# A change to a kernel

A Trainium2 kernel in raw Bass. Each change is traced through the code before it is run; then its result is given, and at the end why.

## The inputs

From the reference program:

~~~python
kernel_name = 'mk_macaron_d1_jaxref_r4_932f1e'
_drawn_inputs = setup_inputs
def setup_inputs(seed: int=0):
    np.random.seed(seed)
    _w = jnp.asarray
    def _L0_attn_setup():
        import jax, jax.numpy as jnp
        from jax import lax
        import numpy as np
        INPUT_DIM, STATE_DIM, CONV_K, EXPAND = (256, 16, 4, 2)
        INNER = INPUT_DIM * EXPAND
        BATCH, SEQ = (2, 512)
        key = jax.random.key(seed)
        ks = jax.random.split(key, 6)
        x = jax.random.normal(ks[0], (BATCH, SEQ, INPUT_DIM), jnp.float32)
        W_in = jax.random.normal(ks[1], (2 * INNER, INPUT_DIM), jnp.float32) * 0.02
        conv_w = jax.random.normal(ks[2], (INNER, 1, CONV_K), jnp.float32) * 0.1
        conv_b = jnp.zeros((INNER,), jnp.float32)
        A_log = jax.random.normal(ks[3], (INNER, STATE_DIM), jnp.float32)
        D = jnp.ones((INNER,), jnp.float32)
        W_out = jax.random.normal(ks[4], (INPUT_DIM, INNER), jnp.float32) * 0.02
        return {'x': x, 'W_in': W_in, 'conv_w': conv_w, 'conv_b': conv_b, 'A_log': A_log, 'D': D, 'W_out': W_out}
    _L0_attn_in = _L0_attn_setup()
    def _L0_ffn_setup():
        import jax, jax.numpy as jnp
        import numpy as np
        SINKHORN_ITERS = 8
        TEMPERATURE = 1.0
        EPS = 1e-06
        def sinkhorn(t):
            t = jnp.log(jnp.clip(t, EPS)) / TEMPERATURE
            for _ in range(SINKHORN_ITERS):
                t = t - jax.nn.logsumexp(t, axis=-2, keepdims=True)
                t = t - jax.nn.logsumexp(t, axis=-1, keepdims=True)
            return jnp.exp(t)
        key = jax.random.key(seed)
        k1, k2, k3 = jax.random.split(key, 3)
        B, N, D, E = (4, 1024, 256, 8)
        x = jax.random.normal(k1, (B, N, D), dtype=jnp.float32)
        gate_w = jax.random.normal(k2, (D, E), dtype=jnp.float32) * D ** (-0.5)
        experts = jax.random.normal(k3, (E, D, D), dtype=jnp.float32) * D ** (-0.5)
        return {'x': x, 'gate_w': gate_w, 'experts': experts}
    _L0_ffn_in = _L0_ffn_setup()
    _d = {'L0_attn_x': _L0_attn_in['x'], 'L0_attn_W_in': _L0_attn_in['W_in'], 'L0_attn_conv_w': _L0_attn_in['conv_w'], 'L0_attn_conv_b': _L0_attn_in['conv_b'], 'L0_attn_A_log': _L0_attn_in['A_log'], 'L0_attn_D': _L0_attn_in['D'], 'L0_attn_W_out': _L0_attn_in['W_out'], 'L0_ffn_gate_w': _L0_ffn_in['gate_w'], 'L0_ffn_experts': _L0_ffn_in['experts']}
    _x0 = _d['L0_attn_x']
    _d['L0_attn_x'] = jax.random.normal(jax.random.fold_in(jax.random.key(seed), 1), (8, 2048, 256), dtype=_x0.dtype)
    del _x0
    return _d
def setup_inputs(seed=0):
    import zlib
    import numpy as np
    out = dict(_drawn_inputs(seed))
    spreads = {'L0_attn_conv_b': (0.0, 0.1), 'L0_attn_D': (1.0, 0.592)}
    factors = {'L0_attn_A_log': 7.58}
    for name, (base, spread) in spreads.items():
        noise = np.random.default_rng([zlib.crc32(name.encode()), seed]).standard_normal(out[name].shape)
        drawn = base * np.exp(spread * noise) if base else spread * noise
        out[name] = jnp.asarray(drawn.astype(out[name].dtype))
    for name, factor in factors.items():
        out[name] = (out[name] * factor).astype(out[name].dtype)
    return out
~~~

## The kernel

This version passes the check below. Parts that the changes do not touch are left out, as marked.

~~~python
from contextlib import ExitStack
import numpy as np
import concourse.bass as bass
from concourse import mybir
ALU = mybir.AluOpType
ACT = mybir.ActivationFunctionType
F32 = mybir.dt.float32
BF16 = mybir.dt.bfloat16
I32 = mybir.dt.int32
U32 = mybir.dt.uint32
AX = mybir.AxisListType
P = 128
NB = 8
NT = 2048
D = 256
KD = D // P
T = NT // P
E = 8
M = NT // E
NH = M // P
SL = E * NH
R = NB * E
YR = E * (M + 1)
ITERS = 8
# ... lines 25 to 27 left out
KC = 4
CH = 512
C = NT // CH
LN_EPS = 1e-5
CLIP = 1e-6
# ... lines 33 to 36 left out
def constants(nc, g, w, ctx):
    def sb(name, shape, dt=F32):
        return ctx.enter_context(nc.sbuf_tensor(name, shape, dt))
    g.ident = sb("ident", [P, P])
    g.ones = sb("ones", [P, P])
# ... lines 42 to 55 left out
    g.passed_dve, g.passed_pool, g.passed_sp = (
        ctx.enter_context(nc.semaphore(n)) for n in ("passed_dve", "passed_pool", "passed_sp"))
    with ExitStack() as c2:
        zrow = c2.enter_context(nc.sbuf_tensor("zero_row", [E, D], F32))
        zeroed = c2.enter_context(nc.semaphore("zeroed"))
        loaded = ctx.enter_context(nc.semaphore("weights_loaded"))
        a_loaded = c2.enter_context(nc.semaphore("a_log_loaded"))
        a_exp = c2.enter_context(nc.semaphore("a_exp_done"))
        zero_stored = c2.enter_context(nc.semaphore("zero_rows_stored"))
        block = c2.enter_context(nc.Block())
        @block.gpsimd
        def _(pool):
            nc.gpsimd.memset(zrow[:], 0.0).then_inc(zeroed, 1)
            nc.gpsimd.memset(g.ident[:], 0.0).then_inc(zeroed, 1)
            nc.gpsimd.memset(g.ones[:], 1.0)
            pool.wait_ge(zeroed, 2)
            nc.gpsimd.affine_select(out=g.ident[:], in_=g.ident[:], compare_op=ALU.not_equal, fill=1.0,
                                    base=0, pattern=[[-1, P]], channel_multiplier=1)
            for out, pattern, base, mult in (
                (g.iota_col[:], [[1, P]], 0, 0),
                (g.rank_of[:], [[P, NH]], 1, 1),
                (g.expert_of[:], [[0, NB], [1, E]], 0, 0),
                (g.token_base[:], [[NT, NB]], 0, 0),
            ):
                nc.gpsimd.iota(out, pattern, base=base, channel_multiplier=mult,
                               allow_small_or_imprecise_dtypes=True)
        @block.sync
        def _(sp):
            sp.dma_start(g.neg_a[:], w.A_log.rearrange("(j p) n -> p j n", p=P)).then_inc(a_loaded, 16)
            sp.dma_start(g.gate_w[:], w.gate_w.rearrange("(k p) e -> p k e", p=P)).then_inc(loaded, 16)
            sp.dma_start(g.w_in[:], w.w_in_t.rearrange("(k p) c -> p k c", p=P)).then_inc(loaded, 16)
            sp.dma_start(g.w_out[:], w.w_out_t.rearrange("(j p) d -> p j d", p=P)).then_inc(loaded, 16)
            sp.dma_start(g.conv_w[:], w.conv_w.rearrange("(j p) k -> p j k", p=P)).then_inc(loaded, 16)
            sp.dma_start(g.conv_b[:], w.conv_b_t).then_inc(loaded, 16)
            sp.dma_start(g.skip[:], w.skip_t).then_inc(loaded, 16)
            sp.wait_ge(zeroed, 1)
            for table in g.routed:
                sp.dma_start(table[0:E, :], zrow[:]).then_inc(zero_stored, 16)
            sp.wait_ge(loaded, 6 * 16)
            sp.wait_ge(zero_stored, NB * 16)
        @block.scalar
        def _(act):
            act.wait_ge(a_loaded, 16)
            flat = g.neg_a[:].rearrange("p j n -> p (j n)")
            nc.scalar.activation(flat, flat, ACT.Exp).then_inc(a_exp, 1)
            act.wait_ge(a_exp, 1)
            nc.scalar.mul(flat, flat, -1.0)
def route(nc, g, x, tag):
# ... lines 104 to 124 stand in the diff
        return nc.alloc_semaphore(f"{name}_{tag}")
    U = 4
    NB4 = 4
    G2 = T // 2
    LAG = 2
    PARTS = 4
    TP = T // PARTS
    rows_ = [sb(f"rows{u}", [P, T, D]) for u in range(U)]
# ... lines 133 to 137 left out
    eps = sb("eps", [P, 1])
    wide = sb("wide_gate", [P, KD, 2 * R - E])
    logit_rows = sb("logit_rows", [R, NT])
    turned = [sb(f"turned{i}", [P, KD, 2, P]) for i in range(NB4)]
    ps_turn = [ctx.enter_context(nc.psum_tensor(f"ps_turn{i}_{tag}", [P, CH], F32)) for i in range(NB4)]
    ps_logit = [ctx.enter_context(nc.psum_tensor(f"ps_logit{i}_{tag}", [P, CH], F32)) for i in range(C)]
# ... lines 144 to 149 stand in the diff
    normed, turns_done, logits_done, rows_copied, logits_turned, scaled = (
        sem(n) for n in ("normed", "turns_done", "logits_done", "logit_rows_copied", "logits_turned", "logits_scaled"))
    turned_copied = [sem(n) for n in ("even_copied", "odd_copied")]
# ... lines 153 to 158 stand in the diff
            sp.dma_start(rows_[0][:, i * TP:(i + 1) * TP, :], x_in[0][:, i * TP:(i + 1) * TP, :]).then_inc(first_in[i], 16)
        for b in range(1, U):
            sp.dma_start(rows_[b][:], x_in[b]).then_inc(row_in[b], 16)
        for b in range(NB):
            sp.wait_ge(normed, (b + 1) * T)
            sp.dma_start(xn_out[b], rows_[b % U][:]).then_inc(row_out[b % U], 16)
            if b >= 1 and b - 1 + U < NB:
                sp.wait_ge(row_out[(b - 1) % U], ((b - 1) // U + 1) * 16)
# ... lines 167 to 172 stand in the diff
            dve.wait_ge(turns_done, b * G2 + i + 1)
            dve.wait_ge(logits_done, count(b * G2 + i - NB4 + 1))
            nc.vector.tensor_copy(turned[i % NB4][:].rearrange("p k t n -> p (k t n)"),
                                  ps_turn[i % NB4][:]).then_inc(turned_copied[0], 1)
        def scales(b):
            dve.wait_ge(std_done, b + 1)
            nc.vector.reciprocal(rstd[:, :, b], std[b % 2][:]).then_inc(rstd_done, 1)
            dve.wait_ge(rstd_done, b + 1)
# ... lines 181 to 186 stand in the diff
        for k in range(KD):
            nc.vector.scalar_tensor_tensor(wide[:, k, R - E:R], ps_turn[NB4 - 1][:, 0:E], -1.0 / D, g.gate_w[:, k, :],
                                           ALU.mult, ALU.add).then_inc(wide_set, 1)
        for b in range(NB):
            for t in range(T):
                if t == 0 or (b == 0 and t % TP == 0):
# ... lines 193 to 198 left out
                if t % 4 == 3:
                    copy(b, t // 4 * 2)
# ... lines 201 to 207 left out
        for c in range(0, C, 2):
            dve.wait_ge(logits_done, NB * G2 - G2 + 2 * c + 2)
            nc.vector.tensor_copy(logit_rows[:, c * CH:(c + 1) * CH], ps_logit[c][0:R, :]).then_inc(rows_copied, 1)
        flat = probs[:].rearrange("p t b e -> p (t b) e")
        scale = rstd[:].rearrange("p t b -> p (t b)")
        half = T * NB // 2
        for h in range(2):
            s = slice(h * half, (h + 1) * half)
            dve.wait_ge(logits_turned, (h + 1) * T // 2)
            nc.vector.tensor_tensor(flat[:, s, :], ps_turn[h][:].rearrange("p (q e) -> p q e", e=E),
# ... lines 218 to 224 stand in the diff
            act.wait_ge(turns_done, b * G2 + i + 1)
            act.wait_ge(logits_done, count(b * G2 + i - NB4 + 1))
            nc.scalar.copy(turned[i % NB4][:].rearrange("p k t n -> p (k t n)"),
                           ps_turn[i % NB4][:]).then_inc(turned_copied[1], 1)
        def deviation(b):
# ... lines 230 to 238 left out
        for b in range(NB):
            for i in range(1, G2, 2):
                copy(b, i)
# ... lines 242 to 244 left out
                    for t in range((i - 1) * 2, (i + 1) * 2):
                        normalise(b - 1, t)
        deviation(NB - 1)
        for c in range(1, C, 2):
            act.wait_ge(logits_done, NB * G2 - G2 + 2 * c + 2)
# ... lines 250 to 255 stand in the diff
            for t in (2 * i, 2 * i + 1):
                if t == 0 or (b == 0 and t % TP == 0):
                    pe.wait_ge(*landed(b, t))
            pe.wait_ge(turned_copied[i % 2], count(b * (G2 // 2) + i // 2 - NB4 // 2 + 1))
            if b == 0 and i == NB4 - 1:
                pe.wait_ge(wide_set, 1 + KD)
            for t in (2 * i, 2 * i + 1):
                for k in range(KD):
                    c = k * 2 + t % 2
                    mm = nc.tensor.transpose(ps_turn[i % NB4][:, c * P:(c + 1) * P],
                                             rows_[b % U][:, t, k * P:(k + 1) * P], g.ident[:])
            mm.then_inc(turns_done, 1)
        def logit(b, i):
# ... lines 269 to 271 left out
            first = R - E - b * E
            for k in range(KD):
                mm = nc.tensor.matmul(ps_logit[i // 2][0:R, i % 2 * 2 * P:(i % 2 + 1) * 2 * P], wide[:, k, first:first + R],
                                      turned[i % NB4][:, k, :, :].rearrange("p t n -> p (t n)"),
                                      start=(b == 0 and k == 0 and i % 2 == 0),
                                      stop=(b == NB - 1 and k == KD - 1 and i % 2 == 1))
            mm.then_inc(logits_done, 1)
        for k in range(KD):
            mm = nc.tensor.matmul(ps_turn[NB4 - 1][:, 0:E], g.ones[:], g.gate_w[:, k, :], start=(k == 0), stop=(k == KD - 1))
        mm.then_inc(summed, 1)
        for n in range(NB * G2 + LAG):
            if n < NB * G2:
                transpose(n // G2, n % G2)
            if n >= LAG:
                logit((n - LAG) // G2, (n - LAG) % G2)
        pe.wait_ge(rows_copied, C)
# ... lines 288 to 364 stand in the diff
    def sem(name):
        return nc.alloc_semaphore(f"{name}_{tag}")
# ... lines 367 to 372 stand in the diff
    ps_half = ctx.enter_context(nc.psum_tensor(f"ps_half_{tag}", [P, 2 * NH * P], F32))
    merged_v = [sb(f"merged_v{i}", [R, M]) for i in range(2)]
    merged_i = [sb(f"merged_i{i}", [R, M]) for i in range(2)]
    above, equal, swap, gap = (sb(n, [R, M]) for n in ("above", "equal", "swap", "gap"))
    half_turned, half_copied, mirrored, merge_step = (
        sem(n) for n in ("half_turned", "half_copied", "mirrored", "merge_step"))
# ... lines 379 to 389 left out
    ps_rank = ctx.enter_context(nc.psum_tensor(f"ps_rank_{tag}", [P, R * T], F32))
    ps_t = ctx.enter_context(nc.psum_tensor(f"ps_t_{tag}", [P, CH], F32))
    ps_v = ctx.enter_context(nc.psum_tensor(f"ps_v_{tag}", [P, CH], F32))
    maxed, indexed, replaced, idx_conv, moved, tok_copied, chain, gate_copied = (
        sem(n) for n in ("maxed", "indexed", "replaced", "idx_converted", "slots_turned",
                         "tokens_copied", "index_step", "gates_copied2"))
    part_built, part_used, merged = sem("part_built"), sem("part_used"), sem("merged")
    ps_mirror = ctx.enter_context(nc.psum_tensor(f"ps_mirror_{tag}", [P, 2 * M], F32))
    FINAL = (M.bit_length() - 1) % 2
    block = ctx.enter_context(nc.Block())
    @block.gpsimd
    def _(pool):
        nc.gpsimd.memset(mirror[:], 0.0).then_inc(mirror_made, 1)
        pool.wait_ge(mirror_made, 1)
        nc.gpsimd.affine_select(out=mirror[:], in_=mirror[:], compare_op=ALU.not_equal, fill=1.0,
                                base=1 - P, pattern=[[1, P]], channel_multiplier=1).then_inc(mirror_made, 1)
    @block.vector
    def _(dve):
        for k in range(M // 8):
            s = slice(8 * k, 8 * k + 8)
            if k:
                dve.wait_ge(replaced, k)
            nc.vector.max(vals[:, s], rows[:]).then_inc(maxed, 1)
            dve.wait_ge(maxed, k + 1)
            nc.vector.max_index(idx[:, s], vals[:, s], rows[:]).then_inc(indexed, 1)
            if k + 1 < M // 8:
# ... lines 416 to 421 stand in the diff
                dve.wait_ge(half_turned, 2 * NH)
                nc.vector.tensor_copy(half_t[q][h][:], ps_half[:, (q * NH + h) * P:(q * NH + h + 1) * P]).then_inc(half_copied, 1)
        n_merge = [0]
        def merge(*steps):
            for ins in steps:
                ins.then_inc(merge_step, 1)
            n_merge[0] += len(steps)
            dve.wait_ge(merge_step, n_merge[0])
        def exchange(xv, xi, yv, yi, high, low, shape):
            ab, eq, sw, gp = (shape(buf) for buf in (above, equal, swap, gap))
            steps = [nc.vector.tensor_tensor(ab, yv, xv, ALU.is_gt), nc.vector.tensor_tensor(eq, yv, xv, ALU.is_equal),
# ... lines 433 to 436 left out
            merge(*steps)
            merge(nc.vector.scalar_tensor_tensor(sw, gp, 0.0, eq, ALU.is_lt, ALU.mult))
            merge(nc.vector.tensor_tensor(sw, sw, ab, ALU.add))
            merge(nc.vector.tensor_tensor(gp, gp, sw, ALU.mult))
            steps = [nc.vector.tensor_tensor(high[1], xi, gp, ALU.add)]
            if low:
# ... lines 443 to 449 stand in the diff
        now, d = 0, M // 2
        while d:
            def pairs(buf, k):
                return buf[:].rearrange("r (a k d) -> r a k d", k=2, d=d)[:, :, k, :]
            v, i, v2, i2 = merged_v[now], merged_i[now], merged_v[1 - now], merged_i[1 - now]
# ... lines 455 to 468 left out
        flat = token_f[:].rearrange("p r h -> p (r h)")
        step(nc.vector.tensor_copy(token_i[:], flat))
        step(nc.vector.tensor_scalar(part_i[:], token_i[:], 4, None, ALU.logical_shift_right))
        step(nc.vector.tensor_scalar(tile_i[:], token_i[:], T - 1, None, ALU.bitwise_and))
        step(nc.vector.tensor_copy(part_f[:], part_i[:]))
        step(nc.vector.tensor_copy(tile_f[:], tile_i[:]))
        nc.vector.tensor_tensor(g.slot_token[:], token_f[:].rearrange("p (b e) h -> p b (e h)", b=NB),
                                g.token_base[:].unsqueeze(2).to_broadcast([P, NB, SL]), ALU.add)
        step(nc.vector.tensor_tensor(at_tile[:], tile_f[:].unsqueeze(2).to_broadcast([P, R * NH, T]),
                                     g.iota_col[:, 0:T].unsqueeze(1).to_broadcast([P, R * NH, T]),
                                     ALU.is_equal))
        step(nc.vector.tensor_tensor(at_tile[:].rearrange("p (r h) t -> p r h t", h=NH),
                                     at_tile[:].rearrange("p (r h) t -> p r h t", h=NH),
                                     g.rank_of[:].unsqueeze(1).unsqueeze(3).to_broadcast([P, R, NH, T]), ALU.mult))
        for i in range(R * NH // GQ):
            if i >= NU:
                dve.wait_ge(part_used, (i - NU + 1) * GQ)
            nc.vector.tensor_tensor(at_part[i % NU][:], part_f[:, i * GQ:(i + 1) * GQ].unsqueeze(2).to_broadcast([P, GQ, P]),
                                    g.iota_col[:].unsqueeze(1).to_broadcast([P, GQ, P]), ALU.is_equal
# ... lines 488 to 497 left out
    def _(act):
        act.wait_ge(moved, 2)
        nc.scalar.mul(g.slot_gate[:].rearrange("p b (e h) -> p (b e) h", h=NH),
                      ps_v[:, 0:R * NH].rearrange("p (h r) -> p r h", h=NH), 0.5).then_inc(gate_copied, 1)
    @block.tensor
    def _(pe):
        pe.wait_ge(mirror_made, 2)
        pe.wait_ge(idx_conv, 1)
        for q, src in enumerate((vals, idx_f)):
            for h in range(NH):
                nc.tensor.transpose(ps_half[:, (q * NH + h) * P:(q * NH + h + 1) * P], src[:, h * P:(h + 1) * P], g.ident[:]).then_inc(half_turned, 1)
        for q in range(2):
            for h in range(NH):
                pe.wait_ge(half_copied, q * NH + h + 1)
                first = q * M + (NH - 1 - h) * P
                mm = nc.tensor.matmul(ps_mirror[0:R, first:first + P], half_t[q][h][:, R:P], mirror[:],
                                      start=True, stop=True)
        mm.then_inc(mirrored, 1)
        pe.wait_ge(merged, 1)
        for src, dst in ((merged_i[FINAL], ps_t), (merged_v[FINAL], ps_v)):
            for h in range(NH):
                mm = nc.tensor.transpose(dst[:, h * R:(h + 1) * R], src[:, h * P:(h + 1) * P],
                                         g.ident[0:R, 0:R])
            mm.then_inc(moved, 1)
        for q in range(R * NH):
            row = q // NH
            pe.wait_ge(part_built, q // GQ + 1)
            nc.tensor.matmul(ps_rank[:, row * T:(row + 1) * T], at_part[q // GQ % NU][:, q % GQ, :], at_tile[:, q, :],
                             start=(q % NH == 0), stop=(q % NH == NH - 1)).then_inc(part_used, 1)
def mixer(nc, g, x, ctx):
    def sb(name, shape, dt=F32):
        return ctx.enter_context(nc.sbuf_tensor(name, shape, dt))
    def sem(name):
        return ctx.enter_context(nc.semaphore(name))
    def ps(name):
        return ctx.enter_context(nc.psum_tensor(name, [P, CH], F32))
    TH = T // 2
    NF, NC = 3, 4
    NS, NX, NY, NOUT = 6, 3, 2, 2
# ... lines 537 to 539 left out
    FILL, READ, PICK = FFN, FFN + 7, FFN - 0
# ... lines 541 to 549 left out
    SILU = {9: ((0,), 1), 25: ((), 2), 35: ((1,), None), 40: ((2,), 3), 58: ((3,), 4)}
# ... lines 551 to 577 left out
    ps_sum = [ps(f"ps_states{c}") for c in range(C)]
# ... lines 579 to 581 left out
    ps_rows = [ps(f"ps_rows{i}") for i in range(2)]
# ... lines 583 to 589 left out
        sem(n) for n in ("res_done", "res_copied", "res_gated", "xc_done", "soft_step", "soft_done", "drive_done"))
# ... lines 591 to 594 left out
    pick_turned, pick_copied, expert_done, routed_scaled = (
        sem(n) for n in ("pick_turned", "pick_copied", "expert_done", "routed_scaled"))
# ... lines 597 to 599 left out
    x_in = [sem(f"m_x_in{i}") for i in range(2)]
    x1_stored = [sem(f"x1_stored{i}") for i in range(2)]
    stats_done, moments_done, log_done, rstd_done, shift_done, normed, x1_turned, x1t_copied = (
        sem(n) for n in ("m_stats_done", "m_moments_done", "m_log_var_done", "m_rstd_done", "m_shift_done",
                         "m_normed", "x1_turned", "x1t_copied"))
# ... lines 605 to 639 left out
    def bank_user(branch, b, j, c):
# ... lines 641 to 644 left out
        copied = {"ssm": ssm_copied, "conv": conv_copied, "res": res_copied}
# ... lines 646 to 676 left out
    block = ctx.enter_context(nc.Block())
    @block.sync
    def _(sp):
        def load_expert(nb, e):
            sp.wait_ge(expert_done, count(nb * SL + (e - 2) * NH + NH if e >= 2 else nb * SL))
# ... lines 682 to 690 left out
        def store_x1(nb):
            for i in range(2):
                sp.wait_ge(x_in[i], (nb + 1) * 16)
                sp.dma_start(x2_v[bass.ds(nb, 1), :, i * TH:(i + 1) * TH, :].rearrange("a p t d -> p (a t) d"),
                             x1[:, i * TH:(i + 1) * TH, :]).then_inc(x1_stored[i], 16)
        def body(b, first, more, last):
            if first:
                for i in range(2):
                    sp.wait_ge(x_in[i], (b + 1) * 16)
# ... lines 700 to 710 left out
            if more:
                for i in range(2):
                    sp.wait_ge(x_in[i], (b + 2) * 16)
# ... lines 714 to 725 left out
    def _(pool):
# ... lines 727 to 749 left out
        def add_x(nb, i):
            pool.wait_ge(back_in[i], (nb + 1) * 16 * TH)
            pool.sem_inc(g.passed_pool, 1)
            nc.gpsimd.dma_start(out=x1[:, i * TH:(i + 1) * TH, :],
                                in_=x_v[bass.ds(nb, 1), :, i * TH:(i + 1) * TH, :].rearrange("a p t d -> p (a t) d"),
                                accum_op=ALU.add).then_inc(x_in[i], 16)
        def add_result(b, i):
            if i == 0:
                for half in range(2):
                    pool.wait_ge(x1_stored[half], (b + 1) * 16)
            pool.wait_ge(out_copied, b * G2 + (i + 1) * 1)
            pool.sem_inc(g.passed_pool, 1)
            nc.gpsimd.dma_start(out=x2_v[bass.ds(b, 1), :, 2 * i:2 * i + 2, :].rearrange("a p t d -> p (a t) d"),
                                in_=rows_out[i % NOUT][:], accum_op=ALU.add).then_inc(x2_added[i % NOUT], 16)
        def add_step(b, j):
            pool.wait_ge(soft_done, b * J + j + 1)
            pool.sem_inc(g.passed_pool, 1)
            nc.gpsimd.dma_start(out=delta[j % 2][:], in_=xc_now[j], accum_op=ALU.add).then_inc(step_added[j % 2], 16)
# ... lines 768 to 807 left out
    def _(dve):
# ... lines 809 to 818 left out
        def measure(nb, t):
            if t % TH == 0:
                dve.wait_ge(x_in[t // TH], (nb + 1) * 16)
# ... lines 822 to 827 left out
        def scales(nb, i):
            half = slice(i * TH, (i + 1) * TH)
# ... lines 830 to 833 left out
        def gate(b, j):
# ... lines 835 to 837 left out
            for c in range(C):
                s = slice(c * CH, (c + 1) * CH)
                nc.vector.tensor_tensor(gate_of[j][:, s], ps_sum[c][:], gate_of[j][:, s], ALU.mult).then_inc(gated, 1)
# ... lines 841 to 852 left out
        def body(b, first, more, last):
# ... lines 854 to 857 left out
            for j in range(J):
                for n in range(N):
# ... lines 860 to 863 left out
                    nc.vector.tensor_tensor_scan(state[held(q)][:], state[held(q)][:], drive[j % 2][:], 0.0,
                                                 ALU.mult, ALU.add).then_inc(state_ready, 1)
# ... lines 866 to 901 left out
    def _(act):
        def read_bank(nb, s):
            act.wait_ge(pick_turned, nb * SL + min(s + 1, SL))
            act.wait_ge(expert_done, nb * SL + s)
# ... lines 906 to 914 left out
        def deviation(nb, i):
            half = slice(i * TH, (i + 1) * TH)
            act.wait_ge(moments_done, nb * T + (i + 1) * TH)
            act.wait_ge(normed, count((nb - 1) * T + (i + 1) * TH))
            nc.scalar.activation(rstd[:, half], moments[:, half, 1], ACT.Ln, bias=eps[:, 0:1]).then_inc(log_done, 1)
            act.wait_ge(log_done, 2 * nb + i + 1)
            nc.scalar.activation(rstd[:, half], rstd[:, half], ACT.Exp, scale=-0.5).then_inc(rstd_done, 1)
# ... lines 922 to 927 left out
        def copy_turned(nb, i):
            act.wait_ge(x1_turned, nb * G2 + i + 1)
            nc.scalar.copy(x1t[:].rearrange("p k (n t) -> p t k n", t=T)[:, 2 * i:2 * i + 2],
                           ps_rows[i % 2][:].rearrange("p (t k n) -> p t k n", t=2, k=KD)).then_inc(x1t_copied, 1)
        def copy_ssm(b, j, c):
# ... lines 933 to 936 left out
            nc.scalar.copy(conv_in[:, KC - 1 + c * CH:KC - 1 + (c + 1) * CH], ps_proj[c % 2][:]).then_inc(ssm_copied, 1)
        def copy_conv(b, j, c):
# ... lines 939 to 942 left out
            nc.scalar.copy(delta[j % 2][:, c * CH:(c + 1) * CH], ps_proj[c % 2][:]).then_inc(conv_copied, 1)
# ... lines 944 to 949 left out
        def begin_sum(b, j):
            act.wait_ge(*pair_landed(b, j * (N // 2)))
            for c in range(C):
                act.wait_ge(sum_opened, (b * J + j - 1) * C + c + 1)
                nc.scalar.copy(ps_sum[c][:], state[held(j * N + 1)][:, c * CH:(c + 1) * CH]).then_inc(sum_begun, 1)
        def copy_res(b, j, c):
# ... lines 956 to 959 left out
            nc.scalar.copy(gate_of[j][:, c * CH:(c + 1) * CH], ps_proj[c % 2][:]).then_inc(res_copied, 1)
# ... lines 961 to 991 left out
        def body(b, first, more, last):
            for j in range(J):
                for n in range(N):
# ... lines 995 to 1025 left out
                    gates, unit = SILU.get(q, ((), None))
# ... lines 1027 to 1038 left out
        for s in range(SL + 1):
            if s < SL:
                act.wait_ge(pick_turned, s + 1)
                act.wait_ge(expert_done, count(s - 1))
                nc.scalar.copy(picked_t[s % 2][:].rearrange("p k n -> p (k n)"), ps_sum[s % 2][:, 0:KD * P]
                               ).then_inc(pick_copied, 1)
            if s:
                act.wait_ge(expert_done, s)
# ... lines 1047 to 1058 left out
        for branch, _, unit, c in opening:
# ... lines 1060 to 1070 left out
    def _(pe):
        def fill_bank(nb, s):
# ... lines 1073 to 1077 left out
            if s:
                e = (s - 1) // NH
                pe.wait_ge(expert_in[e % 2], (nb * (E // 2) + e // 2 + 1) * 16)
                for k in range(KD):
                    mm = nc.tensor.matmul(ps_rows[0][:, CH - D:CH], picked_t[(s - 1) % 2][:, k, :], expert[e % 2][:, k, :],
                                          start=(k == 0), stop=(k == KD - 1))
                mm.then_inc(expert_done, 1)
            if s < SL:
                full = [len([v for v in range(SL) if v % NX == i]) for i in range(NX)]
                pe.wait_ge(picked_in[s % NX], (nb * full[s % NX] + s // NX + 1) * 16)
                for k in range(KD):
                    mm = nc.tensor.transpose(ps_rows[0][:, k * P:(k + 1) * P], picked[s % NX][:, k * P:(k + 1) * P], g.ident[:])
                mm.then_inc(pick_turned, 1)
        def turn_x1(nb, i):
# ... lines 1092 to 1098 left out
            for t in (2 * i, 2 * i + 1):
                for k in range(KD):
                    c = (t % 2) * KD + k
                    mm = nc.tensor.transpose(ps_rows[i % 2][:, c * P:(c + 1) * P], x1[:, t, k * P:(k + 1) * P], g.ident[:])
            mm.then_inc(x1_turned, 1)
        def project(bank, col, c):
            for k in range(KD):
                mm = nc.tensor.matmul(ps_proj[bank][:], g.w_in[:, k, col:col + P], x1t[:, k, c * CH:(c + 1) * CH],
# ... lines 1107 to 1114 left out
        def convolve(b, j, c):
# ... lines 1116 to 1118 left out
            for k in range(KC):
                mm = nc.tensor.matmul(ps_proj[c % 2][:], tap[:, j * KC + k, :], conv_in[:, c * CH + k:c * CH + k + CH],
# ... lines 1121 to 1125 left out
        def project_out(b, r, last):
# ... lines 1127 to 1131 left out
            for t in (2 * r, 2 * r + 1):
                for j in range(J):
                    mm = nc.tensor.matmul(out_bank(r, last)[:, (t % 2) * D:(t % 2 + 1) * D],
# ... lines 1135 to 1143 left out
        def body(b, first, more, last):
            for j in range(J):
                for n in range(1, N, 2):
# ... lines 1147 to 1154 left out
                    for c in range(C if n > 1 or opening else 0):
# ... lines 1156 to 1159 left out
                        mm = nc.tensor.matmul(ps_sum[c][:], g.ident[:], state[held(q)][:, c * CH:(c + 1) * CH],
# ... lines 1161 to 1179 left out
        for s in range(SL + 1):
            if s < SL:
                pe.wait_ge(picked_in[s % NX], (s // NX + 1) * 16)
                pe.wait_ge(pick_copied, count(s - 1))
                for k in range(KD):
                    mm = nc.tensor.transpose(ps_sum[s % 2][:, k * P:(k + 1) * P], picked[s % NX][:, k * P:(k + 1) * P], g.ident[:])
                mm.then_inc(pick_turned, 1)
            if s:
# ... lines 1188 to 1191 left out
                for k in range(KD):
                    mm = nc.tensor.matmul(ps_sum[2 + (s - 1) % 2][:, 0:D], picked_t[(s - 1) % 2][:, k, :], expert[e % 2][:, k, :],
# ... lines 1194 to 1198 left out
        for branch, _, unit, c in opening:
# ... lines 1200 to 1207 left out
def ffn(nc, g, x, out, ctx):
    def sb(name, shape, dt=F32):
        return ctx.enter_context(nc.sbuf_tensor(name, shape, dt))
    def sem(name):
        return ctx.enter_context(nc.semaphore(name))
    def ps(name):
        return ctx.enter_context(nc.psum_tensor(name, [P, CH], F32))
    NX = NY = NK = 8
# ... lines 1216 to 1225 left out
    ps_turn = [ps(f"f_ps_turn{i}") for i in range(NT4)]
# ... lines 1227 to 1231 left out
    x_in = [sem(f"f_x_in{i}") for i in range(2)]
    out_stored = [sem(f"f_out_stored{i}") for i in range(2)]
    turned, copied, product, scaled, added = (
        sem(n) for n in ("f_turned", "f_copied", "f_product", "f_scaled", "f_added"))
# ... lines 1236 to 1238 left out
    block = ctx.enter_context(nc.Block())
# ... lines 1240 to 1248 left out
    def _(sp):
        def load_x(b):
            sp.dma_start(total[b % 2][:], x_v[b]).then_inc(x_in[b % 2], 16)
        def turn(b):
            for s in range(SL):
                e, h = s // NH, s % NH
                if there(b):
                    sp.wait_ge(scaled, b * SL + s + 1)
                    sp.dma_start(routed_v[b][e, 1 + h * P:1 + (h + 1) * P, :],
                                 routed[s % NY][:]).then_inc(routed_out[s % NY], 16)
                if s == LOAD and there(b - 1) and there(b - 3):
                    sp.wait_ge(out_stored[(b - 1) % 2], (b - 1) // 2 * 16)
                    load_x(b - 1)
                if s == JOIN - SL + 2 and there(b - 2):
                    sp.wait_ge(added, (b - 1) * T)
                    sp.dma_start(out_v[b - 2], total[b % 2][:]).then_inc(out_stored[b % 2], 16)
        for e in range(E):
            sp.dma_start(expert[:, e, :, :], g.experts[e].rearrange("(k p) f -> p k f", p=P)).then_inc(expert_in, 16)
        load_x(0)
        load_x(1)
        rounds(turn)
        for odd in range(2):
            sp.wait_ge(out_stored[odd], NB // 2 * 16)
    @block.gpsimd
    def _(pool):
        def turn(b):
            for s in range(SL):
                if there(b):
                    if s == 0:
                        pool.wait_ge(now_set, b + 1)
                    pool.wait_ge(turned, count(b * SL + s - NX + 1))
                    pool.sem_inc(g.passed_pool, 1)
                    nc.gpsimd.indirect_dma_start(
                        out=picked[s % NX][:], out_offset=None, in_=g.normed,
                        in_offset=bass.IndirectOffsetOnAxis(ap=slot_now[b % 2][:, s:s + 1].bitcast(U32), axis=0)
                    ).then_inc(picked_in[s % NX], 16)
                m, t = behind(b, s, BRING)
                if there(m):
                    if t == 0:
                        pool.wait_ge(rows_set, m + 1)
                        for k in range(NY):
                            pool.wait_ge(routed_out[k], (m + 1) * 16 * (SL // NY))
                    pool.wait_ge(added, count(m * T + t - NK + 1))
                    pool.sem_inc(g.passed_pool, 1)
                    nc.gpsimd.indirect_dma_start(
                        out=back[t % NK][:], out_offset=None, in_=g.routed[m],
                        in_offset=bass.IndirectOffsetOnAxis(ap=row_now[m % 2][:, t:t + 1].bitcast(U32), axis=0)
                    ).then_inc(back_in[t % NK], 16)
        rounds(turn)
# ... lines 1298 to 1330 left out
    def _(act):
        def slots(b):
            for s in range(SL):
                act.wait_ge(product, b * SL + s + 1)
                act.wait_ge(routed_out[s % NY], (b * (SL // NY) + s // NY) * 16)
                nc.scalar.activation(routed[s % NY][:], ps_out[s % NT4][:, 0:D], ACT.Identity,
                                     scale=g.slot_gate[:, bass.ds(b, 1), s:s + 1].rearrange("p a s -> p (a s)")).then_inc(scaled, 1)
        slots(0)
        with act.Fori(1, NB) as b:
            slots(b)
    @block.tensor
    def _(pe):
        def turn(b, s):
            pe.wait_ge(picked_in[s % NX], (b * (SL // NX) + s // NX + 1) * 16)
            pe.wait_ge(copied, count(b * SL + s - NT4 + 1))
            for k in range(KD):
                mm = nc.tensor.transpose(ps_turn[s % NT4][:, k * P:(k + 1) * P], picked[s % NX][:, k * P:(k + 1) * P], g.ident[:])
            mm.then_inc(turned, 1)
        def apply_expert(b, s):
            pe.wait_ge(copied, b * SL + s + 1)
            pe.wait_ge(scaled, count(b * SL + s - NT4 + 1))
            for k in range(KD):
                mm = nc.tensor.matmul(ps_out[s % NT4][:, 0:D], picked_t[s % NT4][:, k, :], expert[:, s // NH, k, :],
                                      start=(k == 0), stop=(k == KD - 1))
            mm.then_inc(product, 1)
        def slots(b):
            for s in range(SL + 1):
                if s < SL:
                    turn(b, s)
                if s == 1 and isinstance(b, int):
                    pe.wait_ge(expert_in, E * 16)
                if s:
                    apply_expert(b, s - 1)
        slots(0)
        with pe.Fori(1, NB) as b:
            slots(b)
# ... lines 1367 to 1375 left out
def kernel(L0_attn_x, L0_attn_W_in, L0_attn_conv_w, L0_attn_conv_b, L0_attn_A_log, L0_attn_D, L0_attn_W_out,
# ... lines 1377 to 1384 left out
        return nc.dram_tensor(name, a.shape, mybir.dt.from_np(a.dtype), kind="ExternalInput").ap()
# ... lines 1386 to 1396 left out
    g.normed = nc.dram_tensor("normed_rows", (NB * NT, D), F32).ap()
# ... lines 1398 to 1402 left out
~~~

## The check

Each version is built for the chip and then run in the instruction-level simulator with its race detector on. The run must end, and the outputs must be finite and agree with the reference within bounds. A version can fail by a data race, a semaphore race, a deadlock, NaN or inf, wrong values, a read of memory that it has not written, or a refusal by the build. The simulator fills memory that was never written with NaN and refuses most reads of bytes that still belong to an earlier tile. The race detector takes semaphore waits and drains, with what follows from them, as order. Queue order serves between TensorE's matmuls and transposes, except in the row-tile case below; on another engine it does not order a compute instruction's write after an earlier compute instruction's read, whatever the distance. It also counts as data races, when nothing orders them, two engines on one PSUM bank and 32-partition quadrant, reads included; two matmuls from different row tiles of one tiling mode into one bank and quadrant; and two Pool instructions in which different Q7 cores both read or both write the same 16 partitions, the cores being counted from each operand's start partition. A wait on an engine's compute instruction covers its earlier compute instructions. Most reads of SBUF or PSUM bytes last written under another tensor's name are refused, padding included.

## Change 1, to the kernel above

~~~diff
--- before.py
+++ after.py
@@ -104,21 +104,15 @@
     x_in = x.rearrange("b (p t) d -> b p t d", t=T)
     xn_out = g.normed.rearrange("(b p t) d -> b p t d", p=P, t=T)
     with ExitStack() as ctx:
-        def sb(name, shape, dt=F32):
-            return ctx.enter_context(nc.sbuf_tensor(f"{name}_{tag}", shape, dt))
-        def sem(name):
-            return nc.alloc_semaphore(f"{name}_{tag}")
         held = nc.snapshot_sems()
-        probs = sb("probs", [P, T, NB, E])
+        rows = ctx.enter_context(nc.sbuf_tensor(f"gate_rows_{tag}", [P, NT // 2], F32))
         with ExitStack() as c1:
-            logits_stage(nc, g, x_in, xn_out, probs, tag, c1)
-        with ExitStack() as c1:
-            rows = sinkhorn_stage(nc, g, probs, tag, ctx, c1)
+            gates_stage(nc, g, x_in, xn_out, rows, tag, c1)
         with ExitStack() as c1:
             top_stage(nc, g, rows, tag, c1)
         nc.clear_and_free_semaphores(nc.allocated_since(held))
         nc.all_engine_barrier()
-def logits_stage(nc, g, x_in, xn_out, probs, tag, ctx):
+def gates_stage(nc, g, x_in, xn_out, rows, tag, ctx):
     def sb(name, shape, dt=F32):
         return ctx.enter_context(nc.sbuf_tensor(f"{name}_{tag}", shape, dt))
     def sem(name):
@@ -144,6 +138,25 @@
     first_in = [sem(f"first_in{i}") for i in range(PARTS)]
     row_in = [sem(f"row_in{u}") for u in range(U)]
     row_out = [sem(f"row_out{u}") for u in range(U)]
+    H = 2
+    HB = NB // H
+    probs = sb("probs", [P, T, NB, E])
+    r = sb("token_scale", [P, T, NB])
+    token_sum = sb("token_sum", [P, T, NB])
+    scaled_p = sb("scaled_probs", [P, T, NB, E])
+    gates = sb("gates", [P, T // 2, 2, NB, E])
+    own = sb("own_batch", [HB, HB, E])
+    expert_scale = [sb(f"expert_scale{h}", [HB, HB, E]) for h in range(H)]
+    inverse = [sb(f"inverse{h}", [HB, HB * E]) for h in range(H)]
+    inverse_done = [sem(f"inverse_done{h}") for h in range(H)]
+    ps_sum = [ps_logit[h][0:HB, 0:HB * E] for h in range(H)]
+    ps_scale = [ps_logit[H + h][:, 0:HB * E] for h in range(H)]
+    ps_rows = ps_turn
+    own_made, probs_ready, sums_ready, gates_done, rows_turned = (
+        sem(n) for n in ("own_made", "probs_ready", "sums_ready", "gates_done", "rows_turned"))
+    r_done, sums_done, expert_done, scale_spread, token_scaled = (
+        [sem(f"{n}{h}") for h in range(H)] for n in ("token_scale_done", "expert_sums_done", "expert_scale_done",
+                                                     "scale_spread", "token_scaled"))
     eps_set, summed, wide_set, stats_done, moments_done, std_done, rstd_done, shift_done = (
         sem(n) for n in ("eps_set", "gate_summed", "wide_gate_set", "stats_done", "moments_done", "std_done", "rstd_done",
                          "shift_done"))
@@ -153,6 +166,12 @@
     block = ctx.enter_context(nc.Block())
     def landed(b, t):
         return (first_in[t // TP], 16) if b == 0 else (row_in[b % U], (b // U + (b % U > 0)) * 16)
+    @block.gpsimd
+    def _(pool):
+        nc.gpsimd.memset(own[:], 0.0).then_inc(own_made, 1)
+        pool.wait_ge(own_made, 1)
+        nc.gpsimd.affine_select(out=own[:], in_=own[:], compare_op=ALU.not_equal, fill=1.0,
+                                base=0, pattern=[[1, HB], [0, E]], channel_multiplier=-1).then_inc(own_made, 1)
     @block.sync
     def _(sp):
         for i in range(PARTS):
@@ -167,6 +186,10 @@
                 sp.dma_start(rows_[(b - 1) % U][:], x_in[b - 1 + U]).then_inc(row_in[(b - 1) % U], 16)
         for u in range(U):
             sp.wait_ge(row_out[u], 16 * NB // U)
+    def copy_rows(engine_copy, eng, i):
+        eng.wait_ge(rows_turned, 2 * (i + 1))
+        engine_copy(rows[:].rearrange("r (p t) -> r t p", t=T // 2)[:, 2 * i:2 * i + 2, :],
+                    ps_rows[i][:, 0:2 * P].rearrange("r (t p) -> r t p", p=P))
     @block.vector
     def _(dve):
         def copy(b, i):
@@ -181,6 +204,8 @@
             nc.vector.scalar_tensor_tensor(shift[b % 2][:], moments[b % 2][:, :, 0], -1.0, rstd[:, :, b],
                                            ALU.mult, ALU.mult).then_inc(shift_done, 1)
         nc.vector.memset(eps[:], LN_EPS).then_inc(eps_set, 1)
+        for h in range(H):
+            nc.vector.memset(r[:, :, h * HB:(h + 1) * HB], 1.0).then_inc(r_done[h], 1)
         nc.vector.memset(wide[:], 0.0).then_inc(wide_set, 1)
         dve.wait_ge(wide_set, 1)
         dve.wait_ge(summed, 1)
@@ -218,7 +243,46 @@
                                     scale[:, s].unsqueeze(2).to_broadcast([P, half, E]), ALU.mult).then_inc(scaled, 1)
         dve.wait_ge(scaled, 2)
         flat = probs[:].rearrange("p t b e -> p (t b e)")
-        nc.vector.tensor_scalar(flat, flat, CLIP, None, ALU.max)
+        nc.vector.tensor_scalar(flat, flat, CLIP, None, ALU.max).then_inc(probs_ready, 1)
+        def scale_of_experts(h, i):
+            dve.wait_ge(sums_done[h], i + 1)
+            nc.vector.reciprocal(inverse[h][:], ps_sum[h]).then_inc(inverse_done[h], 1)
+            dve.wait_ge(inverse_done[h], i + 1)
+            nc.vector.tensor_tensor(expert_scale[h][:].rearrange("q b e -> q (b e)"), inverse[h][:],
+                                    own[:].rearrange("q b e -> q (b e)"), ALU.mult).then_inc(expert_done[h], 1)
+        def sums_of_tokens(h, i):
+            part = slice(h * HB, (h + 1) * HB)
+            dve.wait_ge(scale_spread[h], i + 1)
+            nc.vector.tensor_tensor(scaled_p[:, :, part, :].rearrange("p t b e -> p t (b e)"),
+                                    probs[:, :, part, :].rearrange("p t b e -> p t (b e)"),
+                                    ps_scale[h].unsqueeze(1).to_broadcast([P, T, HB * E]), ALU.mult
+                                    ).then_inc(token_scaled[h], 1)
+            dve.wait_ge(token_scaled[h], i + 1)
+            nc.vector.tensor_reduce(token_sum[:, :, part], scaled_p[:, :, part, :], AX.X, ALU.add).then_inc(sums_ready, 1)
+        def scale_of_tokens(h, i):
+            part = slice(h * HB, (h + 1) * HB)
+            dve.wait_ge(sums_ready, H * i + h + 1)
+            nc.vector.reciprocal(r[:, :, part], token_sum[:, :, part]).then_inc(r_done[h], 1)
+        dve.wait_ge(probs_ready, 1)
+        dve.wait_ge(own_made, 2)
+        scale_of_experts(0, 0)
+        for i in range(ITERS):
+            for h in range(H):
+                sums_of_tokens(h, i)
+                if h + 1 < H:
+                    scale_of_experts(h + 1, i)
+                elif i + 1 < ITERS:
+                    scale_of_experts(0, i + 1)
+                scale_of_tokens(h, i)
+        for h in range(H):
+            dve.wait_ge(r_done[h], ITERS + 1)
+        for k in range(2):
+            half = slice(k * T // 2, (k + 1) * T // 2)
+            nc.vector.tensor_tensor(gates[:, :, k, :, :], scaled_p[:, half, :, :],
+                                    r[:, half, :].unsqueeze(3).to_broadcast([P, T // 2, NB, E]), ALU.mult
+                                    ).then_inc(gates_done, 1)
+        for i in range(0, T // 4, 2):
+            copy_rows(nc.vector.tensor_copy, dve, i)
     @block.scalar
     def _(act):
         def copy(b, i):
@@ -250,6 +314,8 @@
             nc.scalar.copy(logit_rows[:, c * CH:(c + 1) * CH], ps_logit[c][0:R, :]).then_inc(rows_copied, 1)
         for t in range(T):
             normalise(NB - 1, t)
+        for i in range(1, T // 4, 2):
+            copy_rows(nc.scalar.copy, act, i)
     @block.tensor
     def _(pe):
         def transpose(b, i):
@@ -288,77 +354,30 @@
         for t in range(T):
             nc.tensor.transpose(ps_turn[t * 2 // T][:, t % (T // 2) * R:(t % (T // 2) + 1) * R],
                                 logit_rows[:, t * P:(t + 1) * P], g.ident[0:R, 0:R]).then_inc(logits_turned, 1)
-def sinkhorn_stage(nc, g, probs, tag, outer, ctx):
-    def sb(name, shape, dt=F32, c=ctx):
-        return c.enter_context(nc.sbuf_tensor(f"{name}_{tag}", shape, dt))
-    def sem(name):
-        return nc.alloc_semaphore(f"{name}_{tag}")
-    rows = sb("gate_rows", [P, NT // 2], c=outer)
-    second = sb("second_halves", [R, NT // 2])
-    HP = P // 2
-    r = sb("token_scale", [P, T * NB])
-    c_ = sb("expert_scale", [P, R])
-    token_sum = sb("token_sum", [P, T * NB])
-    tile_sum = sb("tile_sum", [P, R])
-    tile_sums_done = sem("tile_sums")
-    scaled = sb("scaled", [P, T * NB, E])
-    weighted = sb("weighted", [P, T, R])
-    ps_sum = ctx.enter_context(nc.psum_tensor(f"ps_sum_{tag}", [P, CH], F32))
-    ps_rows = [ctx.enter_context(nc.psum_tensor(f"ps_rows{i}_{tag}", [P, CH], F32)) for i in range(4)]
-    weighted_done, sums_done, c_done, scaled_done, token_sums_done, r_done, gates_done, turned, copied, half_moved = (
-        sem(n) for n in ("weighted", "expert_sums", "expert_scale", "scaled", "token_sums", "token_scale",
-                         "gates", "gates_turned", "gates_copied", "half_moved"))
-    block = ctx.enter_context(nc.Block())
-    flat = probs[:].rearrange("p t b e -> p (t b) e")
-    @block.vector
-    def _(dve):
-        nc.vector.memset(r[:], 1.0).then_inc(r_done, 1)
+        def sums_of_experts(h, i):
+            pe.wait_ge(r_done[h], i + 1)
+            for t in range(T):
+                mm = nc.tensor.matmul(ps_sum[h], r[:, t, h * HB:(h + 1) * HB],
+                                      probs[:, t, h * HB:(h + 1) * HB, :].rearrange("p b e -> p (b e)"),
+                                      start=(t == 0), stop=(t == T - 1))
+            mm.then_inc(sums_done[h], 1)
+        def spread_scale(h, i):
+            pe.wait_ge(expert_done[h], i + 1)
+            nc.tensor.matmul(ps_scale[h], g.ones[0:HB, :], expert_scale[h][:].rearrange("q b e -> q (b e)"),
+                             start=True, stop=True).then_inc(scale_spread[h], 1)
+        pe.wait_ge(probs_ready, 1)
+        sums_of_experts(0, 0)
         for i in range(ITERS):
-            dve.wait_ge(r_done, i + 1)
-            nc.vector.tensor_tensor(weighted[:].rearrange("p t (b e) -> p (t b) e", e=E), flat,
-                                    r[:].unsqueeze(2).to_broadcast([P, T * NB, E]), ALU.mult
-                                    ).then_inc(weighted_done, 1)
-            dve.wait_ge(weighted_done, i + 1)
-            nc.vector.tensor_reduce(tile_sum[:], weighted[:].rearrange("p t r -> p r t"), AX.X, ALU.add
-                                    ).then_inc(tile_sums_done, 1)
-            dve.wait_ge(sums_done, i + 1)
-            nc.vector.reciprocal(c_[:], ps_sum[:, 0:R]).then_inc(c_done, 1)
-            dve.wait_ge(c_done, i + 1)
-            nc.vector.tensor_tensor(scaled[:].rearrange("p (t b) e -> p t (b e)", b=NB),
-                                    probs[:].rearrange("p t b e -> p t (b e)"),
-                                    c_[:].unsqueeze(1).to_broadcast([P, T, R]), ALU.mult
-                                    ).then_inc(scaled_done, 1)
-            dve.wait_ge(scaled_done, i + 1)
-            nc.vector.tensor_reduce(token_sum[:], scaled[:], AX.X, ALU.add).then_inc(token_sums_done, 1)
-            dve.wait_ge(token_sums_done, i + 1)
-            nc.vector.reciprocal(r[:], token_sum[:]).then_inc(r_done, 1)
-        dve.wait_ge(r_done, ITERS + 1)
-        nc.vector.tensor_tensor(weighted[:].rearrange("p t (b e) -> p (t b) e", e=E), scaled[:],
-                                r[:].unsqueeze(2).to_broadcast([P, T * NB, E]), ALU.mult
-                                ).then_inc(gates_done, 1)
-        for i in range(4):
-            dve.wait_ge(turned, 4 * (i + 1))
-            for h, half in ((1, second), (0, rows)):
-                nc.vector.tensor_copy(half[0:R, :].rearrange("r (p t) -> r t p", t=T)[:, 4 * i:4 * i + 4, :],
-                                      ps_rows[i][0:R, :].rearrange("r (t p) -> r t p", p=P)[:, :, h * HP:(h + 1) * HP]
-                                      ).then_inc(copied, 1)
-    @block.sync
-    def _(sp):
-        sp.wait_ge(copied, 8)
-        sp.dma_start(rows[R:P, :], second[:]).then_inc(half_moved, 16)
-        sp.wait_ge(half_moved, 16)
-    @block.tensor
-    def _(pe):
-        for i in range(ITERS):
-            pe.wait_ge(tile_sums_done, i + 1)
-            if i:
-                pe.wait_ge(c_done, i)
-            nc.tensor.matmul(ps_sum[:, 0:R], g.ones[:], tile_sum[:], start=True, stop=True).then_inc(sums_done, 1)
-        pe.wait_ge(gates_done, 1)
-        for t in range(T):
-            nc.tensor.transpose(ps_rows[t // 4][0:R, (t % 4) * P:(t % 4 + 1) * P], weighted[:, t, :],
-                                g.ident[:]).then_inc(turned, 1)
-    return rows
+            for h in range(H):
+                spread_scale(h, i)
+                if h + 1 < H:
+                    sums_of_experts(h + 1, i)
+                elif i + 1 < ITERS:
+                    sums_of_experts(0, i + 1)
+        pe.wait_ge(gates_done, 2)
+        for t in range(T // 2):
+            nc.tensor.transpose(ps_rows[t // 2][:, t % 2 * P:(t % 2 + 1) * P],
+                                gates[:, t, :, :, :].rearrange("p k b e -> p (k b e)"), g.ident[:]).then_inc(rows_turned, 1)
 def top_stage(nc, g, rows, tag, ctx):
     def sb(name, shape, dt=F32):
         return ctx.enter_context(nc.sbuf_tensor(f"{name}_{tag}", shape, dt))
@@ -367,6 +386,7 @@
     vals = sb("top_vals", [P, M])
     idx = sb("top_idx", [P, M], U32)
     idx_f = sb("top_idx_f", [P, M])
+    idx_hi, idx_lo = (sb(n, [P, M], U32) for n in ("top_idx_hi", "top_idx_lo"))
     half_t = [[sb(f"half_t{q}_{h}", [P, P]) for h in range(NH)] for q in range(2)]
     mirror = sb("mirror", [P, P])
     mirror_made = sem("mirror_made")
@@ -416,6 +436,11 @@
                 dve.wait_ge(indexed, k + 1)
                 nc.vector.match_replace(rows[:], vals[:, s], rows[:], -1.0).then_inc(replaced, 1)
         dve.wait_ge(indexed, M // 8)
+        nc.vector.tensor_scalar(idx_hi[:], idx[:], 3, 4, ALU.logical_shift_right, ALU.logical_shift_left).then_inc(indexed, 1)
+        nc.vector.tensor_scalar(idx_lo[:], idx[:], T // 2 - 1, None, ALU.bitwise_and).then_inc(indexed, 1)
+        dve.wait_ge(indexed, M // 8 + 2)
+        nc.vector.tensor_tensor(idx[:], idx_hi[:], idx_lo[:], ALU.bitwise_or).then_inc(indexed, 1)
+        dve.wait_ge(indexed, M // 8 + 3)
         nc.vector.tensor_copy(idx_f[:], idx[:]).then_inc(idx_conv, 1)
         for q in range(2):
             for h in range(NH):
@@ -443,7 +468,7 @@
                 steps.append(nc.vector.tensor_tensor(low[1], yi, gp, ALU.subtract))
             merge(*steps)
         dve.wait_ge(mirrored, 1)
-        merge(nc.vector.tensor_scalar(merged_i[1][:], ps_mirror[0:R, M:2 * M], float(NT // 2), None, ALU.add))
+        merge(nc.vector.tensor_scalar(merged_i[1][:], ps_mirror[0:R, M:2 * M], float(T // 2), None, ALU.add))
         dve.wait_ge(idx_conv, 1)
         exchange(vals[0:R, :], idx_f[0:R, :], ps_mirror[0:R, 0:M], merged_i[1][:],
                  (merged_v[0][:], merged_i[0][:]), None, lambda buf: buf[:])
~~~

### Trace

1. The hunks in order.
 - `route`: `probs` moves inside; `rows` [128, 1024] is allocated outside; `gates_stage` replaces two stages.
 - Buffers: `r`, `token_sum`, `scaled_p`, `gates`, `own`, `expert_scale[h]`, `inverse[h]`. PSUM views are `ps_sum[h]` = `ps_logit[h][0:4, 0:32]`, `ps_scale[h]` = `ps_logit[2+h][:, 0:32]`, `ps_rows = ps_turn`. Semaphores are added.
 - A Pool block builds `own`; `copy_rows` is a shared helper.
 - DVE gets memsets of `r`, `probs_ready`, the Sinkhorn loop, gates, and row copies 0 and 2; ACT gets copies 1 and 3.
 - PE gets sums, spread and row transposes.
 - `top_stage`: `idx_hi`, `idx_lo`, an index remap, and offset 8 instead of 1024.

2. Removed waits. The old stage's Block ended between logits and Sinkhorn. What crossed it was `probs`, now guarded by `probs_ready`: the clip increments it, and DVE and PE both wait for 1. `probs` has no other reader before then. The old DMA `half_moved` goes with buffer `second`.

3. Space. The stage's `rows_` take 64 KiB, `logit_rows` 8, `turned` 8, `probs`, `scaled_p`, `gates` and `rows` 4 each; growth is small. PSUM stays at 4 + 4 banks.

4. The mask. Pool memsets `own` (1), waits 1, then `affine_select` with value b - q: nonzero keeps 0, zero fills 1. It ends at 2, and DVE waits `own_made` 2. `own` is thus a block diagonal [4, 4, 8].

5. Arithmetic. `ps_sum[h]` = sum over t of `r[:, t, 4h:4h+4]`ᵀ times `probs[:, t, part]`, with K=128, M=4, N=32. Row q, block b holds batch q's r against batch b's p; block b=q is the wanted sum. Could an off-diagonal reciprocal be inf, making 0·inf a NaN? `probs` is at least 1e-6 after `ALU.max` and `r` is positive and finite, so every cross sum is positive and finite. `g.ones[0:HB, :]` against `expert_scale` (K=4) sums four rows with one nonzero each: c on all 128 partitions. `sums_of_tokens` and `scale_of_tokens` then match the old formulas.

6. Operands. `ps_scale[h]` is the only PSUM input of its `tensor_tensor`; the reciprocal has one. Every SBUF operand starts at partition 0. `tensor_reduce` takes [128,16,4,8] to [128,16,4]. The gates product has three free dimensions, as the `at_tile` product does. M=4 and K=4 matmuls start at partition 0, so no different row tiles share a bank; `ps_scale` is K=4 at row tile 0, and DVE reads separate its writes.

7. Progress. PE runs sums(0,0), then per i: spread(0,i), sums(1,i), spread(1,i), sums(0,i+1). `r_done[h]` starts at 1 from the memset.
 - i=0: DVE experts(0,0) sets `expert_done[0]`=1; spread(0,0); tokens(0,0); sums(1,0) needs `r_done[1]`≥1, met; experts(1,0); the reciprocal makes `r_done[0]`=2; tokens(1,0); sums(0,1) needs 2, met; experts(0,1); `r_done[1]`=2.
 - i=3: sums(1,3) needs `r_done[1]`≥4, made in trip 2. sums(0,4) needs `r_done[0]`≥5, made just before.
 - i=7: no experts(0,8) and no sums(0,8) on either side. Both `r_done` end at 9 = `ITERS + 1`. `sums_ready` waits are 2i+h+1, up to 16. No cycle.

8. DVE write after read, which queue order does not cover.
 - `scaled_p` part: read by the reduce of i-1; its `sums_ready` was waited for in `scale_of_tokens`.
 - `token_sum` part: read by the reciprocal of i-1, with no direct wait on `r_done` in the loop. Is it open? sums(h,i) waits `r_done[h]`≥i+1, which includes that reciprocal, and DVE waits `sums_done[h]`≥i+1 before tokens(h,i). Ordered through PE.
 - `inverse[h]`: its reader increments `expert_done[h]`, PE waits for it, and DVE waits `scale_spread[h]`.
 - `expert_scale[h]`: PE's read is covered by the same `scale_spread[h]`.
 - `r` part: PE's read ends with `sums_done[h]`≥i+1, awaited in experts(h,i).

9. PSUM reuse. First sums: PE has passed `pe.wait_ge(rows_copied, C)`, all four copies out of `ps_logit` on both engines. Later sums(h,i+1) wait `r_done[h]`≥i+2, later on DVE than the read of `ps_sum[h]`. spread(h,i+1) waits `expert_done[h]`≥i+2, later than the read of `ps_scale[h]`. Banks are separate per h and kind, so no PE/DVE overlap in one bank.

10. Row transposes. `gates_done` 2 follows DVE's reads of `ps_turn[0]` and `[1]`. ACT's last reads of banks 1 and 3 are old `copy` calls; the wait in `logit` is left out, but PE has consumed `turned[1]` and `turned[3]` there, so some wait must stand. t=0..7 fills banks t//2. Copy i waits 2(i+1): 2, 4, 6, 8. DVE reads banks 0 and 2, ACT 1 and 3, while PE has moved on.

11. DVE and ACT both write `rows` concurrently. Position is p·8+t: DVE has t in {0,1,4,5}, ACT {2,3,6,7}. The spans interleave but no byte is shared. All 1024 columns on 128 partitions are written before the Block ends.

12. Index mapping. Partition k·64+(b e), position p·8+t holds token p·16+8k+t. Position 13: (13>>3)<<4 = 16, 13&7 = 5, giving 21; the second half adds `float(T // 2)` = 8, giving 29. Position 1023: 2032|7 = 2039, plus 8 is 2047. The map is monotone within a half, so first-match tie order holds. Across halves indices now interleave; `scalar_tensor_tensor(sw, gp, 0.0, eq, is_lt, mult)` swaps ties by index in the first exchange too. The definition of `gp` is left out, but `xi + gp` fixes it as yi - xi.

13. Index ops. `indexed` is 32 after the rounds, 34 after hi and lo, 35 after the or. Writing `idx` over its readers waits for 34; the conversion waits for 35. Operands are U32 in shift/and/or, which run on raw bits; values below 2048 convert exactly.

14. Nothing fails in the printed lines. The riskiest access is the write of `token_sum` after the reciprocal's read, closed by `pe.wait_ge(r_done[h], i + 1)` with `dve.wait_ge(sums_done[h], i + 1)`. Remaining doubt is rounding in the expert sums near the rank-256 cut, and the interleaved writes of `rows`. The forecast is a pass.

Verdict before the run: it passes the check (chance of passing: 84 in 100).

### Result

The version passed the check. It also gave the right result on a Trainium2 chip.

## Why change 1 passed

A near version failed with a data race:

~~~text
PsumBankConflict: PSUM bank conflict (core 0): DVE READ(ps_turn2_in) and the earlier PE WRITE(ps_turn2_in) both use PSUM bank 2, partitions 0-31, and nothing orders them: the earlier instruction is PE instruction #678 and engine DVE is only synchronized with PE instructions through #676.
Prior Instruction I-1883 :  PE Matmult out=[dt.float32@ps_turn2_in_set+384:[[512, 128], [1, 128]]] in=[dt.float32@ident_set:[[128, 128], [1, 128]], dt.float32@gates_in_set+384:[[1024, 128], [1, 128]]] start_tensor_calc=True stop_tensor_calc=True is_transpose=True tile_size=(128, 128) tile_position=(0, 0)  update:S[rows_turned_in]++1
[cut]
~~~

From that version to this one:

~~~diff
--- before.py
+++ after.py
@@ -152,5 +152,5 @@
     ps_sum = [ps_logit[h][0:HB, 0:HB * E] for h in range(H)]
     ps_scale = [ps_logit[H + h][:, 0:HB * E] for h in range(H)]
-    ps_rows = [ps_turn[2 + i] for i in range(2)]
+    ps_rows = ps_turn
     own_made, probs_ready, sums_ready, gates_done, rows_turned = (
         sem(n) for n in ("own_made", "probs_ready", "sums_ready", "gates_done", "rows_turned"))
@@ -190,5 +190,5 @@
         eng.wait_ge(rows_turned, 2 * (i + 1))
         engine_copy(rows[:].rearrange("r (p t) -> r t p", t=T // 2)[:, 2 * i:2 * i + 2, :],
-                    ps_rows[i // 2][:, i % 2 * 2 * P:(i % 2 + 1) * 2 * P].rearrange("r (t p) -> r t p", p=P))
+                    ps_rows[i][:, 0:2 * P].rearrange("r (t p) -> r t p", p=P))
     @block.vector
     def _(dve):
@@ -377,5 +377,5 @@
         pe.wait_ge(gates_done, 2)
         for t in range(T // 2):
-            nc.tensor.transpose(ps_rows[t // 4][:, t % 4 * P:(t % 4 + 1) * P],
+            nc.tensor.transpose(ps_rows[t // 2][:, t % 2 * P:(t % 2 + 1) * P],
                                 gates[:, t, :, :, :].rearrange("p k b e -> p (k b e)"), g.ident[:]).then_inc(rows_turned, 1)
 def top_stage(nc, g, rows, tag, ctx):
~~~

The weak place is the final turn, where DVE and ACT copy rows out while PE still transposes. `eng.wait_ge(rows_turned, 2 * (i + 1))` covers the transposes only up to the two that copy i reads, so each pair needs a bank to itself. `ps_rows = ps_turn` with `ps_rows[t // 2]` gives that: t=0,1 in bank 0, 2,3 in bank 1, 4,5 in bank 2, 6,7 in bank 3. PE never returns to a bank being copied, and DVE (copies 0, 2) and ACT (copies 1, 3) share none.

The near version put four transposes in a bank through `ps_rows[t // 4]` on `ps_turn[2 + i]`. Its message shows this: the write at `ps_turn2_in_set+384`, from `gates_in_set+384`, is t=3 (3 · 128), PE #678. DVE copy 0 waits for 2, and the message puts that at #676, so t=1. Columns 0-255 and 384-511 do not overlap, yet the bank and quadrant are the same. DVE copy 0 and ACT copy 1 would also have read that one bank with no printed order between them; the message does not name this pair.

The rule is in the message and the Trainium skill's PSUM page: order two engines by bank and quadrant, not by address.

The trace in hindsight. The forecast was right. Step 10 decided it: "t=0..7 fills banks t//2", with copy waits of 2, 4, 6 and 8. The near version had the same waits and lacked the bank for each pair. 

Step 10 leaned on a left-out line for ACT's old reads of banks 1 and 3. A printed one closes it: `pe.wait_ge(rows_copied, C)` counts ACT copies queued after them, and likewise DVE's after its old reads of bank 2. Step 12 inferred `gp`, whose definition is left out, from `xi + gp`. The pass settles the doubts about rounding near the cut and the interleaved writes of `rows`, for the inputs run.

To carry over. When copies on another engine start after only some of the transposes, check that no later transpose, and no other engine's copy, touches the same PSUM bank and quadrant when nothing orders them, even at other columns.
